# A change to a kernel

A Trainium2 kernel in raw Bass. Each change is traced through the code before it is run; then its result is given, and at the end why.

## The inputs

From the reference program:

~~~python
kernel_name = 'mk_seq_postln_d2_jaxref_r8_37b009'
~~~

The reference program's inputs, by name, type and shape:

~~~text
L0_attn_x: float32 [2, 2048, 256]
L0_ffn_gate_W_packed: int32 [2048, 128]
L0_ffn_gate_scales: float32 [2048, 8]
L0_ffn_up_W_packed: int32 [2048, 128]
L0_ffn_up_scales: float32 [2048, 8]
L0_ffn_down_W_packed: int32 [256, 1024]
L0_ffn_down_scales: float32 [256, 64]
L1_attn_W_in: float32 [1156, 256]
L1_attn_W_conv: float32 [640, 1, 4]
L1_attn_b_conv: float32 [640]
L1_attn_dt_bias: float32 [4]
L1_attn_A_log: float32 [4]
L1_attn_D: float32 [4]
L1_attn_norm_w: float32 [512]
L1_attn_W_out: float32 [256, 512]
L1_ffn_w_gate: float32 [256, 1024]
L1_ffn_w_up: float32 [256, 1024]
L1_ffn_w_down: float32 [1024, 256]
~~~

## The kernel

This version passes the check below. Parts that the changes do not touch are left out, as marked.

~~~python
from contextlib import ExitStack
import concourse.bass as bass
from concourse import mybir
ALU = mybir.AluOpType
ACT = mybir.ActivationFunctionType
F32 = mybir.dt.float32
F32R = mybir.dt.float32r
BF16 = mybir.dt.bfloat16
I32 = mybir.dt.int32
AX_X = mybir.AxisListType.X
P = 128
BATCH, SEQ, H = 2, 2048, 256
T = BATCH * SEQ
TOK = 512
NT = TOK // P
GROUPS = T // TOK
GPB = GROUPS // BATCH
KT = H // P
EPS = 1e-5
MLP0 = 2048
NB0 = MLP0 // P
JOBS = 12
D_INNER, D_STATE, HEADS, HEADDIM, TAPS = 512, 64, 4, 128, 4
CONV_DIM = D_INNER + 2 * D_STATE
D_IN = 2 * D_INNER + 2 * D_STATE + HEADS
XB = CONV_DIM // P
MLP1 = 1024
RANK = 4
MB = MLP1 // RANK // P
DT_STEPS = 11
RANK_STEPS = 6
FIX = 5
RES = 4
W1_PIECE = 3 * KT * MLP1 // GROUPS
def exact3(pe, out, w_hi, w_lo, m_hi, m_lo, start, stop, **kw):
    pe.matmul(out, w_hi, m_lo, start=start, stop=False, **kw)
    pe.matmul(out, w_lo, m_hi, start=False, stop=False, **kw)
    return pe.matmul(out, w_hi, m_hi, start=False, stop=stop, **kw)
def build(nc, x_in, xt_in, codes, scales, w_in, conv_w, conv_b, dt_bias, a_log, d_skip, norm_w, w_out, w_mlp1, out):
    ctx = ExitStack()
    with ctx:
        def sb(name, shape, dt, stack=ctx):
            return stack.enter_context(nc.sbuf_tensor(name, shape, dt))
        def sem(name):
            return ctx.enter_context(nc.semaphore(name))
        x2_dram = nc.dram_tensor("x2_scratch", (T, H), F32, kind="Internal").ap()
        x3_dram = nc.dram_tensor("x3_scratch", (T, H), F32, kind="Internal").ap()
        bank = [ctx.enter_context(nc.psum_tensor(f"bank{i}", [P, 512], F32)) for i in range(8)]
# ... lines 49 to 54 stand in the diff
        XBC_LANE = (lane_r, lane_p, lane_r, lane_q, lane_r)
        ACS_LANE = lane_q
        def z_lane(n, t):
            if isinstance(n, int) and n == 0:
                return (lane_p, lane_r, lane_r, lane_p)[t]
            return (lane_q, lane_p, lane_p, lane_p)[t]
        def seg_lane(t, more=True):
            return (lane_r, lane_q, lane_p if more else lane_q, lane_q)[t]
        def turn(n, j):
            return j if isinstance(n, int) and n == 0 else (j + 1) % XB
        X2_AT, XBC_AT = 6, 9
        def early(i):
            return ps_t[i % 2]
        wide_i = sb("wide_i", [P, 3 * P], F32)
        ident = wide_i[:, P:2 * P]
        m_half = sb("m_half", [P, NT], F32)
        eps4 = sb("eps4", [P, NT], F32)
        upto = sb("upto", [P, P], F32)
        below = sb("below", [P, P], F32)
        below_r = sb("below_r", [P, P], F32R)
        ones = sb("ones", [P, D_STATE], F32)
        eps_rms = sb("eps_rms", [P, 1], F32)
        cw = sb("cw", [P, XB, TAPS], F32)
        cb = sb("cb", [P, XB], F32)
        dtb = sb("dtb", [P, HEADS], F32)
        a4 = sb("a4", [P, HEADS], F32)
        d4 = sb("d4", [P, HEADS], F32)
        nw = sb("nw", [P, HEADS], F32)
        tail = sb("tail", [P, BATCH, XB, TAPS - 1], F32)
        hfix = sb("hfix", [P, BATCH, XB, TAPS - 1], F32)
        hpart = sb("hpart", [P, 2, XB, TAPS - 1], F32)
        win_h = sb("win_h", [P, KT, D_IN], F32R)
# ... lines 87 to 111 left out
        soft_wt = sb("soft_wt", [P, BATCH, 2, KT * H], F32R, mlp0)
        nmax = sb("nmax", [P, BATCH, 2], F32, mlp0)
        rsum = sb("rsum", [P, BATCH, 2], F32, mlp0)
        rinv = sb("rinv", [P, BATCH, 2], F32, mlp0)
# ... lines 116 to 136 left out
        at_l = sb("at_l", [P, KT, TOK], F32R, phase_b)
        gl = sb("gl", [P, 2, TOK], F32, phase_b)
        hb = sb("hb", [P, 2, TOK], F32, phase_b)
        hh = sb("hh", [P, 2, TOK], F32R, phase_b)
        hl = sb("hl", [P, 2, TOK], F32R, phase_b)
        yb = sb("yb", [P, NT, H], F32, phase_b)
        phase_b.close()
        mlp0.close()
        w1_h = sb("w1_h", [P, GROUPS, W1_PIECE], F32R)
        w1_l = sb("w1_l", [P, GROUPS, W1_PIECE], F32R)
        phase_c = ExitStack()
        def cs(name, shape, dt=F32):
            return sb(name, shape, dt, phase_c)
        acc = cs("acc", [P, 2, TOK])
        xc = cs("xc", [P, 2, HEADS, TOK])
        w1_raw = cs("w1_raw", [P, W1_PIECE])
        bc = cs("bc", [P, 2, TOK])
        ct = cs("ct", [D_STATE, 2, TOK])
        zs = cs("zs", [P, NT, D_INNER])
        ee = cs("ee", [P, NT, HEADS, P])
        d0 = cs("d0", [P, NT, HEADS])
        dt_rows = cs("dt_rows", [P, TOK])
        dax = cs("dax", [P, NT * HEADS])
        de = cs("de", [P, NT * HEADS])
        du = cs("du", [P, NT * HEADS])
        dl = cs("dl", [P, NT * HEADS])
        um = cs("um", [P, NT * HEADS])
        dl2 = cs("dl2", [P, NT * HEADS])
        drec = cs("drec", [P, NT * HEADS])
        dm1 = cs("dm1", [P, NT * HEADS])
        dm2 = cs("dm2", [P, NT * HEADS])
        dden = cs("dden", [P, NT * HEADS])
# ... lines 169 to 175 stand in the diff
        au_l = cs("au_l", [P, NT, HEADS, P], F32R)
        mm_ = cs("mm_", [P, 2, HEADS, P])
        xtk = cs("xtk", [P, 2, HEADS, HEADDIM])
        bw = cs("bw", [P, 2, HEADS, D_STATE])
        xsd = cs("xsd", [P, 2, HEADS, HEADDIM])
        xd = cs("xd", [P, 2, HEADS, HEADDIM])
        yo = cs("yo", [P, 2, HEADS, HEADDIM])
        gg = cs("gg", [P, 2, D_INNER])
        ss = cs("ss", [P, 2])
# ... lines 185 to 191 stand in the diff
        def ds(name, shape, dt=F32):
            return sb(name, shape, dt, phase_d)
        dg = ds("dg", [P, 2, TOK])
        dh = ds("dh", [P, MB, RANK, TOK])
        dab = ds("dab", [P, MB, RANK, TOK])
        beats = ds("beats", [P, 6, TOK], BF16)
        rank = ds("rank", [P, RANK, TOK], BF16)
        dhh = ds("dhh", [P, MB, RANK, TOK], F32R)
        dhl = ds("dhl", [P, MB, RANK, TOK], F32R)
        res = ds("res", [P, RES, NT, H])
        phase_d.close()
        s_const = sem("constants_ready")
        s_x = [sem(f"x_loaded{i}") for i in range(GROUPS)]
        s_w = [sem(f"codes_loaded{i}") for i in range(2)]
        s_xs_free = sem("xs_free")
        s_xs_hi = sem("xs_hi_ready")
        s_xs_lo = sem("xs_lo_ready")
        s_sc_mm = sem("scores_done")
        s_nmax = sem("score_max_ready")
        s_exp = sem("score_exp_ready")
        s_rinv = sem("softmax_sum_inverted")
        s_soft = sem("softmax_ready")
        s_smt = sem("softmax_transposed")
        s_swh = sem("softmax_hi_ready")
        s_swl = sem("softmax_lo_ready")
        s_deq = sem("dequant_steps_dve")
        s_wf = sem("weights_f32_ready")
        s_whi = sem("weights_hi_ready")
        s_wlo = sem("weights_lo_ready")
        s_xg = sem("front_x_loaded")
        s_xt_hi = sem("xt_hi_ready")
# ... lines 223 to 257 left out
        c_acs = sem("decay_sums_done")
        c_ea = sem("decays_ready")
# ... lines 260 to 278 left out
        c_m = sem("mixing_ready")
        c_xtk = sem("x_tok_ready")
        c_xd = sem("x_skip_ready")
        c_yoff = sem("y_off_done")
# ... lines 283 to 285 left out
        c_yo = sem("y_off_scaled")
# ... lines 287 to 342 left out
        FROM_1 = [s_y, c_xtk, c_gm, c_bw, c_yo, c_g1, c_ds, c_y3, c_ss, c_rr, c_yo2, d_y]
        FROM_16 = [s_x2st, d_st, *c_x3st]
        @block.sync
        def _(sp):
# ... lines 347 to 397 left out
            def store_x3(b, i, half, k):
                sp.wait_ge(c_x3, k + 2)
                sp.dma_start(x3_rows[b * GPB + i, :, 2 * half:2 * half + 2], y3[:, 2 * half:2 * half + 2]).then_inc(c_x3st[half], 16)
            def step(s, b, i, more):
# ... lines 402 to 405 left out
                elif b == 0:
                    for half in range(2):
                        sp.wait_ge(c_x3st[half], 16 * s + 16)
# ... lines 409 to 420 left out
            for half in range(2):
                sp.wait_ge(c_x3st[half], 16 * GROUPS + 16)
# ... lines 423 to 437 left out
        def _(pool):
# ... lines 439 to 444 left out
            pool.memset(ones[:], 1.0).then_inc(s_const, 1)
# ... lines 446 to 461 left out
            def inv_std(f, mv_, ve_, r_, s_in, s_out):
                pool.wait_ge(s_in, 2 * NT * (f + 1))
                pool.tensor_tensor(ve_[:], mv_[:, :, 1], eps4[:], ALU.add).then_inc(s_out, 1)
# ... lines 465 to 475 left out
            for k in range(HEADS):
                pool.tensor_scalar(wo_raw[:, k], wo_raw[:, k], nw[:, k:k + 1], float(D_INNER) ** 0.5, ALU.mult,
                                   ALU.mult).then_inc(c_wcs, 1)
# ... lines 479 to 488 left out
            def halo_terms(n, b):
# ... lines 490 to 492 left out
                pool.tensor_tensor(hfix[:, b], tail[:, b], weight[0], ALU.mult).then_inc(c_fix, 1)
                pool.tensor_tensor(hpart[:, 0, :, 0:2], tail[:, b, :, 1:3], weight[1], ALU.mult).then_inc(c_fix, 1)
                pool.tensor_tensor(hpart[:, 1, :, 0:1], tail[:, b, :, 2:3], weight[2], ALU.mult).then_inc(c_fix, 1)
                pool.wait_ge(c_fix, FIX * n + 2)
                pool.tensor_tensor(hfix[:, b, :, 0:2], hfix[:, b, :, 0:2], hpart[:, 0, :, 0:2], ALU.add).then_inc(c_fix, 1)
                pool.wait_ge(c_fix, FIX * n + 4)
                pool.tensor_tensor(hfix[:, b, :, 0:1], hfix[:, b, :, 0:1], hpart[:, 1, :, 0:1], ALU.add).then_inc(c_fix, 1)
# ... lines 500 to 503 left out
            def rates_split(n):
                pool.wait_ge(c_dtc, DT_STEPS * (n + 1))
                pool.wait_ge(c_seg, NT * n)
                pool.tensor_tensor(adt_h[:], adt[:], ones[:, 0:NT * HEADS].rearrange("p (t h) -> p t h", h=HEADS),
                                   ALU.mult).then_inc(c_ahl, 1)
                pool.wait_ge(c_ahl, 2 * n + 1)
                pool.tensor_tensor(adt_l[:], adt[:], adt_h[:].bitcast(F32), ALU.subtract).then_inc(c_ahl, 1)
                pool.wait_ge(c_ahl, 2 * n + 2)
            def masked_decay(n, t):
                mask = upto[:].unsqueeze(1).broadcast_to([P, HEADS, P])
                pool.tensor_tensor(au_h[:, t], mask, adt_h[:, t].bitcast(F32).unsqueeze(2).broadcast_to([P, HEADS, P]),
                                   ALU.mult).then_inc(c_au, 1)
                pool.tensor_tensor(au_l[:, t], mask, adt_l[:, t].unsqueeze(2).broadcast_to([P, HEADS, P]),
                                   ALU.mult).then_inc(c_au, 1)
            def inv_std_chunk(k, c):
                pool.wait_ge(c_ln3, 2 * k + 2)
                pool.tensor_tensor(ve[:, c:c + 1], mv[:, c, 1:2], eps4[:, 0:1], ALU.add).then_inc(c_ln3r, 1)
# ... lines 521 to 524 left out
                pool.tensor_tensor(nmr[:, c:c + 1], nmr[:, c:c + 1], rstd[:, c:c + 1], ALU.mult).then_inc(c_ln3r, 1)
            def inv_rms(k, u):
                pool.wait_ge(c_ss, k + 1 + 1)
                pool.wait_ge(c_y3, (k if isinstance(k, int) and k == 0 else k - 1) + 1)
                pool.tensor_tensor(rr[:, u:u + 1], ss[:, u:u + 1], eps_rms[:], ALU.add).then_inc(c_rr, 1)
                pool.wait_ge(c_rr, 2 * k + 1 + 1)
                pool.tensor_tensor(rr[:, u:u + 1], rr[:, u:u + 1], m_half[:, 0:1], ALU.pow).then_inc(c_rr, 1)
            def x_skip(k, u):
# ... lines 533 to 535 left out
                pool.tensor_tensor(xd[:, u], xtk[:, u], d4[:].unsqueeze(2).broadcast_to([P, HEADS, P]),
                                   ALU.mult).then_inc(c_xd, 1)
            def y_off_skip(k, u):
                pool.wait_ge(c_yo, k + 1 + 1)
                pool.wait_ge(c_xd, k + 1)
                pool.tensor_tensor(xd[:, u], yo[:, u], xd[:, u], ALU.add).then_inc(c_yo2, 1)
            def gate_rows(k, u, c):
                pool.wait_ge(c_g1, k + 1 + 1)
                pool.wait_ge(c_zs, k + 1)
                pool.tensor_tensor(gg[:, u], gg[:, u], zs[:, c], ALU.mult).then_inc(c_g, 1)
# ... lines 546 to 590 left out
            pool.memset(state[:], 0.0).then_inc(c_st, 1)
# ... lines 592 to 612 left out
        def _(act):
            def copy(dst, src):
                return act.activation(dst, src, ACT.Copy)
# ... lines 616 to 626 left out
            def score_exp(b):
                act.wait_ge(s_nmax, b + 1)
                for i in range(2):
                    act.activation(soft(b)[:, i], scores_of(b)[:, i * H:(i + 1) * H], ACT.Exp, bias=nmax[:, b, i:i + 1],
# ... lines 631 to 683 left out
            act.activation(a4[:], a4[:], ACT.Exp).then_inc(c_a4, 1)
# ... lines 685 to 696 left out
            def xbc_in(n, b, j, place=None, in_xc=False):
                src, at = place if place is not None else XBC_LANE[j], turn(n, j)
                act.wait_ge(c_xbc, XB * n + at + 1)
                if place is None:
                    act.wait_ge(c_silu, XB * n + max(at - 1, 0))
                act.wait_ge(c_fix, FIX * (n + 1))
                copy(tail[:, b, j], src[:, TOK - TAPS + 1:])
                act.activation(xc[:, b, j] if in_xc else acc[:, at % 2], src[:], ACT.Identity, bias=cb[:, j:j + 1],
                               scale=cw[:, j, TAPS - 1:TAPS]).then_inc(c_xin, 1)
            def conv_silu(n, b, j, in_xc=False):
                at = turn(n, j)
                act.wait_ge(c_cv, TAPS * (XB * n + at + 1))
                act.activation(xc[:, b, j] if j < HEADS else bc[:, b], xc[:, b, j] if in_xc else acc[:, at % 2],
                               ACT.Silu).then_inc(c_silu, 1)
            def z_silu(n, t):
                act.wait_ge(c_zp, NT * n + t + 1)
                if not isinstance(n, int) or n > 0:
                    act.wait_ge(c_g, NT * n + t - 3)
                act.activation(zs[:, t], z_lane(n, t)[:], ACT.Silu).then_inc(c_zs, 1)
            def x2_hi(n, k):
                act.wait_ge(c_t, KT * n + k + 1)
                copy(xt_h[:, k], T_LANE[k][:]).then_inc(c_xth, 1)
            def dt_keep(n):
                act.wait_ge(c_dtp, n + 1)
                copy(dt_rows[:], DT_LANE[:]).then_inc(c_dtk, 1)
            def dt_exp(n):
                act.wait_ge(c_dtc, DT_STEPS * n + 2)
                act.activation(de[:], dax[:], ACT.Exp).then_inc(c_dta, 1)
            def dt_ln(n):
                act.wait_ge(c_dtc, DT_STEPS * n + 3)
                act.activation(dl[:], du[:], ACT.Ln).then_inc(c_dta, 1)
# ... lines 728 to 734 stand in the diff
                    act.wait_ge(c_bw, NT * n + t - 2)
                act.wait_ge(c_seg, NT * n + t + 1)
                act.activation(ee[:, t].rearrange("p h l -> p (h l)"), seg_lane(t, more)[:], ACT.Exp).then_inc(c_e, 1)
            def g_hi(k, u):
                act.wait_ge(c_gT, k + 1)
                copy(gt_h[:, u].rearrange("p h t -> p (h t)"), ps_g[:]).then_inc(c_gth, 1)
            def ln3_apply(k, c):
                act.wait_ge(c_ln3r, 4 * k + 4)
                act.activation(y3[:, c], y3[:, c], ACT.Identity, bias=nmr[:, c:c + 1],
                               scale=rstd[:, c:c + 1]).then_inc(c_x3, 1)
            def y_off(s, b, k, c, u):
# ... lines 746 to 752 stand in the diff
                act.wait_ge(c_tr, k + 1)
                if not isinstance(k, int) or k > 1:
                    act.wait_ge(c_xd, k - 1)
                copy(xtk[:, u].rearrange("p h d -> p (h d)"), ps_x[:]).then_inc(c_xtk, 1)
            def x_times_dt(n, b, k, c, u):
                act.wait_ge(c_tr, k + 1)
                act.wait_ge(c_dtc, DT_STEPS * n + 10)
                if not isinstance(k, int) or k > 1:
                    act.wait_ge(c_y, k - 1)
                    act.wait_ge(c_ds, k)
                for h in range(HEADS):
                    x = act.activation(xsd[:, u, h], ps_x[:, h * HEADDIM:(h + 1) * HEADDIM], ACT.Copy,
                                       scale=dtv[:, b, c, h:h + 1])
                x.then_inc(c_xsd, 1)
            def square(k, u):
                act.wait_ge(c_g, k + 1)
                act.wait_ge(c_ss, k + 1)
                act.wait_ge(c_rr, 2 * k + 1)
                act.activation(yo[:, u].rearrange("p h d -> p (h d)"), gg[:, u], ACT.Square, accum_out=ss[:, u:u + 1]).then_inc(c_ss, 1)
            def mlp1_high(s):
                act.wait_ge(c_w1r, 16 * (s + 1))
                copy(w1_h[:, s], w1_raw[:]).then_inc(c_w1h, 1)
            def keep_rest(s, b, k):
                act.wait_ge(c_y3, k + 2 + 1)
                copy(rest[:], xg[:, b, 2:]).then_inc(c_rest, 1)
            def x3_first(k):
                act.wait_ge(d_t, k + 1)
                copy(xt_h[:, k], bank[k][:]).then_inc(d_th, 1)
            def step(s, b, i, nxt):
                k = NT * s
                before = not isinstance(s, int) or s > 0
# ... lines 784 to 928 left out
        def _(dve):
            def dequant(j):
# ... lines 931 to 940 left out
                for nib in range(2):
                    if j > 0:
                        dve.wait_ge(s_wlo, 2 * (j - 1) + nib + 1)
                    dve.scalar_tensor_tensor(wf[:, nib], mag[:, nib].bitcast(F32), 2.0 ** 126, sc[:, u],
                                             ALU.mult, ALU.mult).then_inc(s_wf, 1)
# ... lines 946 to 955 left out
            def softmax_scale(b):
# ... lines 957 to 959 left out
                for i in range(2):
                    w = dve.scalar_tensor_tensor(soft(b)[:, i], soft(b)[:, i], rinv[:, b, i:i + 1],
                                                 wide_i[:, P * (1 - i):P * (1 - i) + H], ALU.mult, ALU.add)
# ... lines 963 to 988 left out
            def ln1_apply(f):
# ... lines 990 to 992 left out
                for t in range(NT):
                    dve.tensor_scalar(x1[:, t], ctx_tile[t], mv[:, t, 0:1], rstd[:, t:t + 1],
                                      ALU.subtract, ALU.mult).then_inc(s_x1, 1)
            def gated(g, n):
                dve.wait_ge(s_gelu, NB0 * g + n + 1)
                dve.wait_ge(s_up, NB0 * g + n + 1)
                dve.tensor_tensor(hb[:, n % 2], gl[:, n % 2], ps_up[n % 2][:], ALU.mult).then_inc(s_h, 1)
# ... lines 1000 to 1002 left out
            def add_x1(g):
                dve.wait_ge(s_down, g + 1)
                dve.wait_ge(s_x1r, g + 1)
                for t in range(NT):
                    dve.tensor_tensor(yb[:, t], down_tile[t], x1_res[:, t], ALU.add).then_inc(s_y, 1)
# ... lines 1008 to 1010 left out
            def ln2_apply(g):
                dve.wait_ge(s_ln2r, 2 * (g + 1))
                if isinstance(g, int) and g == 0:
                    dve.wait_ge(s_smt, BATCH)
                dve.wait_ge(s_x2st, 16 * g + 16)
                for t in range(NT):
                    dve.tensor_scalar(xo[:, t], yb[:, t], mvb[:, t, 0:1], rstdb[:, t:t + 1],
                                      ALU.subtract, ALU.mult).then_inc(s_x2, 1)
# ... lines 1019 to 1071 left out
            def conv(n, b, j, in_xc=False, in_early=False):
# ... lines 1073 to 1077 left out
                dve.tensor_tensor(sums[:, 0:TAPS - 1], sums[:, 0:TAPS - 1], hfix[:, b, j], ALU.add).then_inc(c_cv, 1)
                for tap in range(TAPS - 1):
                    late = TAPS - 1 - tap
                    dve.wait_ge(c_cv, TAPS * (XB * n + at) + tap + 1)
                    dve.scalar_tensor_tensor(sums[:, late:], src[:, 0:TOK - late], cw[:, j, tap:tap + 1], sums[:, late:],
                                             ALU.mult, ALU.add).then_inc(c_cv, 1)
# ... lines 1084 to 1087 left out
            def dt_bias_added(n):
                dve.wait_ge(c_dtt, n + 1)
                dt_done(n, 1, dve.tensor_tensor(d0[:], DT_LANE[:, 0:NT * P].rearrange("p (t h) -> p t h", h=P)[:, :, P - HEADS:],
                                                dtb[:].unsqueeze(1).broadcast_to([P, NT, HEADS]), ALU.add))
                dt_done(n, 2, dve.scalar_tensor_tensor(dax[:], d_flat, -1.0, d_flat, ALU.mult, ALU.min))
            def dt_one_plus(n):
                dve.wait_ge(c_dta, 2 * n + 1)
                dt_done(n, 3, dve.tensor_scalar(du[:], de[:], 1.0, None, ALU.add))
            def dt_ratio(n):
                dt_done(n, 4, dve.tensor_scalar(um[:], du[:], -1.0, None, ALU.add))
                dt_done(n, 5, dve.scalar_tensor_tensor(dden[:], um[:], 0.0, um[:], ALU.is_equal, ALU.add))
                dt_done(n, 6, dve.reciprocal(drec[:], dden[:]))
                dt_done(n, 7, dve.tensor_tensor(dm1[:], de[:], drec[:], ALU.mult))
            def dt_and_rate(n, b):
                dve.wait_ge(c_dta, 2 * n + 2)
                dt_done(n, 8, dve.scalar_tensor_tensor(dl2[:], um[:], 0.0, dl[:], ALU.is_equal, ALU.add))
                dt_done(n, 9, dve.tensor_tensor(dm2[:], dm1[:], dl2[:], ALU.mult))
                dt_done(n, 10, dve.scalar_tensor_tensor(dtv[:, b].rearrange("p t h -> p (t h)"), d_flat, 0.0, dm2[:],
                                                        ALU.max, ALU.add))
                if not isinstance(n, int) or n > 0:
                    dve.wait_ge(c_acs, n)
                dt_done(n, 11, dve.scalar_tensor_tensor(adt[:], dtv[:, b], -1.0, a4[:].unsqueeze(1).broadcast_to([P, NT, HEADS]),
                                                        ALU.mult, ALU.mult))
# ... lines 1111 to 1113 left out
            def c_rows(n, b):
                dve.wait_ge(c_silu, XB * n + turn(n, HEADS) + 1)
                dve.tensor_copy(ct[:, b], bc[D_STATE:2 * D_STATE, b]).then_inc(c_ct, 1)
# ... lines 1117 to 1119 left out
                        gt_h[:, u].rearrange("p h t -> p (h t)")).then_inc(c_gtl, 1)
            def add_out(s, b, k, c, u):
                dve.wait_ge(c_o, k + 1)
                dve.wait_ge(c_rr, 2 * (k + 1) + 1)
                if isinstance(k, int) and k == 0:
                    dve.wait_ge(s_x2st, 16 * GROUPS + 16)
                if c % 2 == 0:
                    dve.wait_ge(c_x3st[c // 2], 16 * s + 16)
                if c == 2:
                    dve.wait_ge(c_rest, s + 1)
                dve.scalar_tensor_tensor(y3[:, c], ps_g[:, 0:H], rr[:, u:u + 1], xg[:, b, c] if c < 2 else rest[:, c - 2],
                                         ALU.mult, ALU.add).then_inc(c_y3, 1)
            def rows_stats(k, c):
                dve.wait_ge(c_y3, k + 2)
                dve.bn_stats(st6[:, c], y3[:, c]).then_inc(c_ln3, 1)
                dve.wait_ge(c_ln3, 2 * k + 1)
                dve.sem_inc(s_seen, 1)
                dve.bn_aggr(mv[:, c], st6[:, c]).then_inc(c_ln3, 1)
            def cb_mask(k):
                dve.wait_ge(c_G, k + 1)
                dve.tensor_tensor(small[:, P:2 * P], small[:, P:2 * P], upto[:], ALU.mult).then_inc(c_gm, 1)
            def b_weighted(k, c, u):
                dve.wait_ge(c_G, k + 1)
                dve.wait_ge(c_e, k + 1)
                dve.tensor_tensor(bw[:, u], small[:, 0:D_STATE].unsqueeze(1).broadcast_to([P, HEADS, D_STATE]),
                                  ee[:, c, :, P - 1].unsqueeze(2).broadcast_to([P, HEADS, D_STATE]), ALU.mult).then_inc(c_bw, 1)
            def mixing(k, c, u):
                dve.wait_ge(c_gm, k + 1 + 1)
                dve.wait_ge(c_e, k + 1)
                dve.tensor_tensor(mm_[:, u], ee[:, c], small[:, P:2 * P].unsqueeze(1).broadcast_to([P, HEADS, P]),
                                  ALU.mult).then_inc(c_m, 1)
            def new_state(s, b, k, c):
# ... lines 1152 to 1160 stand in the diff
                dve.wait_ge(c_yo2, k + 1 + 1)
                dve.tensor_tensor(gg[:, u], ps_y[:], xd[:, u].rearrange("p h d -> p (h d)"), ALU.add).then_inc(c_g1, 1)
            def x3_first_lo(j):
                dve.wait_ge(d_th, j + 1)
                lo_part(xt_l[:, j], bank[j][:], xt_h[:, j]).then_inc(d_tl, 1)
            def step(s, b, i, nxt):
                k = NT * s
                before = not isinstance(s, int) or s > 0
                n, nb = nxt[:2] if nxt else (None, None)
                cb_mask(k)
                b_weighted(k, 0, 0)
                mixing(k, 0, 0)
                for j in range(KT):
                    x2_lo(n, j) if nxt else x3_first_lo(j)
                if before:
                    g_lo(k - 1, 1)
                new_state(s, b, k, 0)
                cb_mask(k + 1)
                b_weighted(k + 1, 1, 1)
                mixing(k + 1, 1, 1)
                y_sum(k, 0)
                if nxt:
                    conv(n, nb, 4)
                if before:
                    add_out(s, 1 - b, k - 1, 3, 1)
                if nxt:
                    dt_bias_added(n)
                cb_mask(k + 2)
                if before:
                    rows_stats(k - 1, 3)
                mixing(k + 2, 2, 0)
                if nxt:
# ... lines 1193 to 1225 left out
                if nxt:
                    c_rows(n, nb)
# ... lines 1228 to 1235 left out
            c_rows(0, 0)
# ... lines 1237 to 1242 left out
            def gated1(m, mb, r, up):
                dve.wait_ge(d_silu, RANK * m + r + 1)
                dve.wait_ge(d_up, RANK * m + r + 1)
                dve.tensor_tensor(dh[:, mb, r], dg[:, r % 2], up[:], ALU.mult).then_inc(d_mul, 1)
# ... lines 1247 to 1261 left out
            def add_ranks(m):
                dve.wait_ge(d_cmp, len(PAIRS) * (m + 1))
                dve.tensor_tensor(rank[:, 0:2], beats[:, 1:4:2], beats[:, 2:5:2], ALU.add).then_inc(d_add, 1)
                dve.tensor_tensor(rank[:, 2:4], beats[:, 1:3], beats[:, 3:5], ALU.add).then_inc(d_add, 1)
                dve.wait_ge(d_add, RANK_STEPS * m + 1)
                dve.tensor_tensor(rank[:, 0], rank[:, 0], beats[:, 0], ALU.add).then_inc(d_add, 1)
# ... lines 1268 to 1270 left out
                dve.tensor_tensor(rank[:, 3], beats[:, 5], rank[:, 3], ALU.add).then_inc(d_add, 1)
            def keep(m, mb, r):
                dve.wait_ge(d_add, RANK_STEPS * m + 3 + r)
                value, op = KEEP[r]
                dve.scalar_tensor_tensor(dab[:, mb, r], rank[:, r], value, dh[:, mb, r], op, ALU.mult).then_inc(d_sel, 1)
# ... lines 1276 to 1288 left out
            def add_x3(g):
                dve.wait_ge(d_down, g + 1)
                if isinstance(g, int) and g == 0:
                    for half in range(2):
                        dve.wait_ge(c_x3st[half], 16 * GROUPS + 16)
                else:
                    dve.wait_ge(d_st, 16 * g + 16)
                for t in range(NT):
                    dve.tensor_tensor(dy[:, t], down_tile[t], res[:, g & RES - 1, t], ALU.add).then_inc(d_y, 1)
# ... lines 1298 to 1300 left out
            def normalise(g):
                dve.wait_ge(d_lnr, 2 * (g + 1))
                for t in range(NT):
                    dve.tensor_scalar(dy[:, t], dy[:, t], mv[:, t, 0:1], rstd[:, t:t + 1], ALU.subtract,
                                      ALU.mult).then_inc(d_out, 1)
# ... lines 1306 to 1336 left out
        def _(pe):
            pe.wait_ge(s_const, 11)
            def scores(f):
                b, u = f // GPB, f % 2
                pe.wait_ge(s_xs_lo, f + 1)
                for t in range(NT):
                    for i in range(2):
                        mm = exact3(pe, scores_of(b)[:, i * H:(i + 1) * H], xs[:, u, t, i * P:i * P + P],
# ... lines 1345 to 1347 left out
                mm.then_inc(s_xs_free, 1)
# ... lines 1349 to 1351 left out
            def softmax_transpose(b):
                pe.wait_ge(s_soft, b + 1)
                for k in range(KT):
                    for i in range(2):
                        mm = pe.transpose(ps_t[1][:, k * H + i * P:k * H + i * P + P], soft(b)[:, i, k * P:k * P + P], ident)
                mm.then_inc(s_smt, 1)
            ctx_tile = [ps_t[t // 2][:, t % 2 * H:t % 2 * H + H] for t in range(NT)]
            down_tile = [ps_down[t // 2][:, t % 2 * H:t % 2 * H + H] for t in range(NT)]
            def context(f, b):
# ... lines 1361 to 1364 left out
                for t in range(NT):
                    for k in range(KT):
                        mm = exact3(pe, ctx_tile[t], xt_h[:, k, t * P:t * P + P], xt_l[:, k, t * P:t * P + P],
                                    soft_wt[:, b, 0, k * H:k * H + H], soft_wt[:, b, 1, k * H:k * H + H],
                                    start=k == 0, stop=k == KT - 1)
                    mm.then_inc(s_ctx, 1)
            def x1_transpose(f):
                pe.wait_ge(s_x1, NT * (f + 1))
                for k in range(KT):
                    for t in range(NT):
                        mm = pe.transpose(ps_t[k][:, t * P:t * P + P],
                                          x1[:, t].rearrange("p (m k) -> p k m", k=KT)[:, k], ident)
                    mm.then_inc(s_at_t, 1)
            def gate_or_up(ps, which, g, n):
# ... lines 1379 to 1383 left out
                for k in range(KT):
                    if which == 0 and n == 0:
                        pe.wait_ge(s_at_lo, KT * g + k + 1)
                    mm = exact3(pe, ps[n % 2][:], w0_hi(piece)[:, k, col:col + P], w0_lo(piece)[:, k, col:col + P],
                                at_h[:, k], at_l[:, k], start=k == 0, stop=k == KT - 1)
                return mm
            def down(g, n):
# ... lines 1391 to 1396 left out
                for t in range(NT):
                    mm = exact3(pe, down_tile[t], hh[:, n % 2, t * P:t * P + P], hl[:, n % 2, t * P:t * P + P],
                                w0_hi(piece)[:, nib, col:col + H], w0_lo(piece)[:, nib, col:col + H],
                                start=n == 0 and t % 2 == 0, stop=n == NB0 - 1, skip_group_check=True)
                if n == NB0 - 1:
                    mm.then_inc(s_down, 1)
# ... lines 1403 to 1441 left out
            def x2_transpose(n, b, i, place, between=None):
                pe.wait_ge(c_xg[b], 16 * (i + 1))
                for k in range(KT):
                    if between is not None and k == 1:
                        between()
                    if between is not None:
                        pe.wait_ge(c_zs, NT * n - 1 + k)
                    for t in range(NT):
                        mm = pe.transpose(place(k)[:, t * P:(t + 1) * P], xg[:, b, t, k * P:(k + 1) * P], ident)
                    mm.then_inc(c_t, 1)
            def in_proj(n, j, place):
                cols = slice(D_INNER + j * P, D_INNER + (j + 1) * P)
                for k in range(KT):
                    mm = exact3(pe, place[:], win_h[:, k, cols], win_l[:, k, cols], xt_h[:, k], xt_l[:, k],
                                start=k == 0, stop=k == KT - 1)
                mm.then_inc(c_xbc, 1)
            def tok_proj(ps, t, cols):
                for k in range(KT):
                    mm = exact3(pe, ps, xt_h[:, k, t * P:(t + 1) * P], xt_l[:, k, t * P:(t + 1) * P],
                                win_h[:, k, cols], win_l[:, k, cols], start=k == 0, stop=k == KT - 1)
                return mm
            def z_proj(n, t):
                if isinstance(n, int) and n == 0:
                    if t == 2:
                        pe.wait_ge(c_zs, 2)
                    if t == 3:
                        pe.wait_ge(c_dtc, 1)
                elif t == 0:
                    pe.wait_ge(c_e, NT * n)
                elif t == 1:
                    pe.wait_ge(c_cv, TAPS * (XB * n + 3))
                else:
                    pe.wait_ge(c_zs, NT * n + t)
                tok_proj(z_lane(n, t)[:], t, slice(0, D_INNER)).then_inc(c_zp, 1)
            def decay_sums(n):
                pe.wait_ge(c_cv, TAPS * XB * (n + 1))
# ... lines 1478 to 1484 stand in the diff
                elif t == 0:
                    pe.wait_ge(c_cv, TAPS * (XB * n + 4))
                elif t == 1:
                    pe.wait_ge(c_ea, 2 * (n + 1))
                elif t == 2 and more:
                    pe.wait_ge(c_xtl, KT * (n + 1) + 1)
                else:
                    pe.wait_ge(c_e, NT * n + (2 if more or t == 2 else 3))
                pe.wait_ge(c_au, 2 * (NT * n + t + 1))
                pe.matmul(seg_lane(t, more)[:], below_r[:], au_h[:, t].rearrange("p h l -> p (h l)"), start=True, stop=False)
                pe.matmul(seg_lane(t, more)[:], below_r[:], au_l[:, t].rearrange("p h l -> p (h l)"),
                          start=False, stop=True).then_inc(c_seg, 1)
            def in_proj_at(n, j):
                pe.wait_ge(c_xtl, KT * (n + 1))
                if j == 0:
                    pe.wait_ge(c_cv, TAPS * (XB * n + 1))
                elif j == 1:
                    pe.wait_ge(c_dtc, DT_STEPS * n + 1)
                elif j == 2:
                    pe.wait_ge(c_cv, TAPS * (XB * n + 2))
                elif j == 3:
                    pe.wait_ge(c_zs, NT * n + 1)
                in_proj(n, j, XBC_LANE[j])
            def x2_turn(n, b, i, k):
                pe.wait_ge(c_xg[b], 16 * (i + 1))
                if k == 0:
                    pe.wait_ge(c_zs, NT * n)
                else:
                    pe.wait_ge(c_e, NT * (n - 1) + 1)
                for t in range(NT):
                    mm = pe.transpose(T_LANE[k][:, t * P:(t + 1) * P], xg[:, b, t, k * P:(k + 1) * P], ident)
                mm.then_inc(c_t, 1)
            def dt_proj(nxt):
# ... lines 1518 to 1521 left out
                cols = slice(D_IN - P, D_IN)
                for k in range(KT):
                    mm = exact3(pe, DT_LANE[:], win_h[:, k, cols], win_l[:, k, cols], xt_h[:, k], xt_l[:, k],
                                start=k == 0, stop=k == KT - 1)
                mm.then_inc(c_dtp, 1)
            def dt_transpose(n):
                pe.wait_ge(c_dtk, n + 1)
                for t in range(NT):
                    mm = pe.transpose(DT_LANE[:, t * P:(t + 1) * P], dt_rows[:, t * P:(t + 1) * P],
                                      wide_i[:, P:2 * P])
                mm.then_inc(c_dtt, 1)
            def g_transpose(k, u):
                pe.wait_ge(c_g, k + 1)
                pe.wait_ge(c_y3, k + 1)
                for h in range(HEADS):
                    mm = pe.transpose(ps_g[:, h * P:(h + 1) * P], gg[:, u, h * P:(h + 1) * P], ident)
                mm.then_inc(c_gT, 1)
            def out_proj(k, u):
                pe.wait_ge(c_gtl, k + 1)
                for h in range(HEADS):
                    mm = exact3(pe, ps_g[:, 0:H], gt_h[:, u, h], gt_l[:, u, h], wo_h[:, h], wo_l[:, h],
                                start=h == 0, stop=h == HEADS - 1)
                mm.then_inc(c_o, 1)
            w1h, w1l = (w[:].rearrange("p a b -> p (a b)") for w in (w1_h, w1_l))
            def x3_transpose(g, place):
                pe.wait_ge(d_x, 16 * (g + 1))
                pe.wait_ge(d_tl, KT * g)
                for k in range(KT):
                    for t in range(NT):
                        mm = pe.transpose(place[k][:, t * P:(t + 1) * P], xg[:, 0, t, k * P:(k + 1) * P], ident)
                    mm.then_inc(d_t, 1)
            def gate_and_up(m, mb, r, g, gate, up):
                for which, ps, s_ in ((0, gate, d_gate), (1, up, d_up)):
                    for k in range(KT):
                        if which == 0 and mb == 0 and r == 0:
                            pe.wait_ge(d_tl, KT * g + k + 1)
                        at = ((which * MB + mb) * RANK + r) * KT * P + k * P
                        mm = exact3(pe, ps[:], w1h[:, at:at + P], w1l[:, at:at + P], xt_h[:, k], xt_l[:, k],
                                    start=k == 0, stop=k == KT - 1)
                    mm.then_inc(s_, 1)
            def x_token_major(k, b, c):
                pe.wait_ge(c_xtk, k + 1)
                pe.wait_ge(c_yo, k + 1)
                for h in range(HEADS):
                    mm = pe.transpose(ps_x[:, h * P:(h + 1) * P], xc[:, b, h, c * P:(c + 1) * P], ident)
                mm.then_inc(c_tr, 1)
            def scores_cb(k, b, c):
                cols = slice(c * P, (c + 1) * P)
                pe.wait_ge(c_gm, k + 1)
                pe.wait_ge(c_bw, k + 1)
                pe.wait_ge(c_m, k)
                pe.matmul(small[:, P:2 * P], bc[0:D_STATE, b, cols], ct[:, b, cols], start=True, stop=True)
                pe.transpose(small[:, 0:D_STATE], bc[0:D_STATE, b, cols],
                             wide_i[0:D_STATE, P:P + D_STATE]).then_inc(c_G, 1)
            def y_off(k, b, c):
                cols = slice(c * P, (c + 1) * P)
                pe.wait_ge(c_st, k + 1)
# ... lines 1579 to 1592 stand in the diff
                pe.wait_ge(c_xsd, k + 1)
                pe.wait_ge(c_g1, k + 1)
                for h in range(HEADS):
                    mm = pe.matmul(ps_y[:, h * HEADDIM:(h + 1) * HEADDIM], mm_[:, u, h], xsd[:, u, h],
                                   start=True, stop=True)
                mm.then_inc(c_y, 1)
            def mlp1_first(c):
                if c > 0:
                    pe.wait_ge(d_mul, c)
                gate_and_up(0, 0, c, 0, bank[0], bank[1])
            def step(s, b, i, nxt):
                k = NT * s
                before = not isinstance(s, int) or s > 0
                n, nb, ni = nxt if nxt else (None, None, None)
                pe.wait_ge(c_silu, XB * s + turn(s, HEADS) + 1)
                pe.wait_ge(c_ct, s + 1)
                y_off(k, b, 0)
                if nxt:
                    x2_turn(n, nb, ni, 0)
                scores_cb(k, b, 0)
                if nxt:
                    x2_turn(n, nb, ni, 1)
                else:
                    pe.wait_ge(c_zs, NT * GROUPS)
                    pe.wait_ge(c_e, NT * s + 1)
                    x3_transpose(0, bank)
                if before:
                    g_transpose(k - 1, 1)
                segment_sums(s, 1)
                state_add(k, 0)
                y_diag(k, 0)
                segment_sums(s, 2, nxt is not None)
# ... lines 1625 to 1689 left out
            z_proj(0, 2)
            z_proj(0, 3)
            segment_sums(0, 0)
            decay_sums(0)
            pe.wait_ge(s_y, NT * GROUPS + 1)
            pe.wait_ge(c_silu, HEADS)
            x_token_major(0, 0, 0)
            for_groups(step)(pe)
            g_transpose(NT * GROUPS - 1, 1)
            out_proj(NT * GROUPS - 1, 1)
            def down1(m, mb, r, g):
                pe.wait_ge(d_lo, RANK * m + r + 1)
                if mb == 0 and r == 0:
                    pe.wait_ge(d_y, NT * g + 1)
                at = 2 * KT * MLP1 + (mb * RANK + r) * H
                for t in range(NT):
                    mm = exact3(pe, down_tile[t], dhh[:, mb, r, t * P:(t + 1) * P], dhl[:, mb, r, t * P:(t + 1) * P],
                                w1h[:, at:at + H], w1l[:, at:at + H], start=mb == 0 and r == 0 and t % 2 == 0,
                                stop=mb == MB - 1 and r == RANK - 1, skip_group_check=True)
                if mb == MB - 1 and r == RANK - 1:
                    mm.then_inc(d_down, 1)
            def unit(m, mb, g, downs=True, front=None):
                m_is_1 = isinstance(m, int) and m == 1
                for r in range(RANK):
                    pe.wait_ge(d_mul, RANK if m_is_1 and r == 0 else RANK * m + r - 1)
                    gate_and_up(m, mb, r, g, ps_gate[r % 2], ps_up[r % 2])
                    if m_is_1 and r == RANK - 1:
                        pe.wait_ge(c_y3, NT * GROUPS + 1)
                        pe.wait_ge(c_st, NT * GROUPS + 1)
                    if front is not None and r == (RANK - 1 if m_is_1 else 1):
                        x3_transpose(front, ps_t)
# ... lines 1721 to 1730 stand in the diff
            with pe.Fori(2, GROUPS - 1) as g:
                unit(MB * g, 0, g)
                unit(MB * g + 1, 1, g, front=g + 1)
            unit(MB * GROUPS - 2, 0, GROUPS - 1)
            unit(MB * GROUPS - 1, 1, GROUPS - 1)
            for m in range(MB * GROUPS - 2, MB * GROUPS):
                for r in range(RANK):
                    down1(m, m % MB, r, GROUPS - 1)
_INS = ["x", "xt", "codes", "scales", "w_in", "conv_w", "conv_b", "dt_bias", "a_log", "d_skip", "norm_w", "w_out",
        "w_mlp1"]
def layout(i):
    import numpy as np
    def by_block(a):
        return a.reshape(a.shape[0], 8, P, 2).transpose(0, 1, 3, 2).reshape(a.shape[0], 4, 512)
    g, u = (by_block(i[f"L0_ffn_{n}_W_packed"].T) for n in ("gate", "up"))
    gs, us = (by_block(i[f"L0_ffn_{n}_scales"].T) for n in ("gate", "up"))
    d = i["L0_ffn_down_W_packed"].T.reshape(4, 2, P, H).transpose(2, 0, 1, 3).reshape(P, 4, 512)
    ds = i["L0_ffn_down_scales"].T.reshape(4, 2, 8, H).transpose(2, 0, 1, 3).reshape(8, 4, 512)
    return {
        "x": i["L0_attn_x"].reshape(T, H),
        "xt": i["L0_attn_x"].reshape(T, H).T,
        "codes": np.stack([g, u, d], 2).reshape(P, JOBS, 512).transpose(1, 0, 2),
        "scales": np.stack([gs, us, ds], 2).reshape(8, JOBS, 512).transpose(1, 0, 2).repeat(P // 8, axis=1),
        "w_in": i["L1_attn_W_in"].T.reshape(KT, P, D_IN).transpose(1, 0, 2),
        "conv_w": i["L1_attn_W_conv"].reshape(XB, P, TAPS).transpose(1, 0, 2),
        "conv_b": i["L1_attn_b_conv"].reshape(XB, P).T,
        "dt_bias": i["L1_attn_dt_bias"].reshape(1, HEADS),
        "a_log": i["L1_attn_A_log"].reshape(1, HEADS),
        "d_skip": i["L1_attn_D"].reshape(1, HEADS),
        "norm_w": i["L1_attn_norm_w"].reshape(HEADS, HEADDIM).T,
        "w_out": i["L1_attn_W_out"].T.reshape(HEADS, HEADDIM, H).transpose(1, 0, 2),
# ... lines 1762 to 1766 left out
def kernel(**inputs):
# ... lines 1768 to 1780 left out
    return r.results[0]["out_0"].reshape(BATCH, SEQ, H)
~~~

## The check

Each version is built for the chip and then run in the instruction-level simulator with its race detector on. The run must end, and the outputs must be finite and agree with the reference within bounds. A version can fail by a data race, a semaphore race, a deadlock, NaN or inf, wrong values, a read of memory that it has not written, or a refusal by the build. The simulator fills memory that was never written with NaN and refuses most reads of bytes that still belong to an earlier tile.

## Change 1, to the kernel above

~~~diff
--- before.py
+++ after.py
@@ -49,6 +49,10 @@
         ps_gate, ps_up, ps_down, ps_t = bank[0:2], bank[2:4], bank[4:6], bank[6:8]
         small, ps_y, ps_yoff, ps_ds, ps_g = bank[2], bank[4], bank[5], bank[6], bank[7]
         ps_x = ps_yoff
+        HALF = HEADS // 2 * HEADDIM
+        yoff_of = (ps_yoff[:, 0:HALF], small[:, HALF:2 * HALF])
+        def rows_of(half):
+            return slice(half * D_STATE, (half + 1) * D_STATE)
         lane_p, lane_q, lane_r = bank[0], bank[3], bank[1]
         T_LANE = (lane_p, lane_r)
         DT_LANE = lane_p
@@ -169,7 +173,7 @@
         dtv = cs("dtv", [P, 2, NT, HEADS])
         adt = cs("adt", [P, NT, HEADS])
         ea = cs("ea", [P, 2, NT, HEADS])
-        et = cs("et", [D_STATE, 2, NT, HEADS])
+        et = cs("et", [P, 2, NT, HEADS // 2])
         adt_h = cs("adt_h", [P, NT, HEADS], F32R)
         adt_l = cs("adt_l", [P, NT, HEADS])
         au_h = cs("au_h", [P, NT, HEADS, P], F32R)
@@ -185,7 +189,7 @@
         rr = cs("rr", [P, 2])
         gt_h = cs("gt_h", [P, 2, HEADS, P], F32R)
         gt_l = cs("gt_l", [P, 2, HEADS, P], F32R)
-        state = cs("state", [D_STATE, BATCH, HEADS, HEADDIM])
+        state = cs("state", [P, BATCH, HEADS // 2, HEADDIM])
         rest = cs("rest", [P, 2, H])
         phase_c.close()
         phase_d = ExitStack()
@@ -728,7 +732,7 @@
             def decays(n, b):
                 act.wait_ge(c_acs, n + 1)
                 act.activation(ea[:, b].rearrange("p t h -> p (t h)"), ACS_LANE[:, 0:16], ACT.Exp).then_inc(c_ea, 1)
-                act.activation(et[:, b].rearrange("p t h -> p (t h)"), ACS_LANE[0:D_STATE, 16:32], ACT.Exp).then_inc(c_ea, 1)
+                act.activation(et[:, b].rearrange("p t h -> p (t h)"), ACS_LANE[:, 16:24], ACT.Exp).then_inc(c_ea, 1)
             def segment_exp(n, t, more=True):
                 if not isinstance(n, int) or n > 0:
                     act.wait_ge(c_m, NT * n + t - 3)
@@ -746,7 +750,7 @@
                 act.wait_ge(c_yoff, k + 1)
                 act.wait_ge(c_ea, 2 * (s + 1))
                 for h in range(HEADS):
-                    y = act.activation(yo[:, u, h], ps_yoff[:, h * HEADDIM:(h + 1) * HEADDIM], ACT.Copy,
+                    y = act.activation(yo[:, u, h], yoff_of[h // 2][:, h % 2 * HEADDIM:(h % 2 + 1) * HEADDIM], ACT.Copy,
                                        scale=ea[:, b, c, h:h + 1])
                 y.then_inc(c_yo, 1)
             def x_token_major(k, u):
@@ -1152,9 +1156,9 @@
                 dve.wait_ge(c_ds, k + 1 + 1)
                 dve.wait_ge(c_ea, 2 * (s + 1))
                 dve.wait_ge(c_st, k + 1)
-                for h in range(HEADS):
-                    st = dve.scalar_tensor_tensor(state[:, b, h], state[:, b, h], et[:, b, c, h:h + 1],
-                                                  ps_ds[0:D_STATE, h * HEADDIM:(h + 1) * HEADDIM], ALU.mult, ALU.add)
+                for j in range(HEADS // 2):
+                    st = dve.scalar_tensor_tensor(state[:, b, j], state[:, b, j], et[:, b, c, j:j + 1],
+                                                  ps_ds[:, j * HEADDIM:(j + 1) * HEADDIM], ALU.mult, ALU.add)
                 st.then_inc(c_st, 1)
             def y_sum(k, u):
                 dve.wait_ge(c_y, k + 1)
@@ -1478,7 +1482,9 @@
                 pe.wait_ge(c_dtc, DT_STEPS * (n + 1))
                 flat = adt[:].rearrange("p t h -> p (t h)")
                 pe.matmul(ACS_LANE[:, 0:16], upto[:], flat, start=True, stop=True)
-                pe.matmul(ACS_LANE[0:D_STATE, 16:32], ones[:], flat, start=True, stop=True).then_inc(c_acs, 1)
+                for half in range(2):
+                    mm = pe.matmul(ACS_LANE[rows_of(half), 16:24], ones[:], adt[:, :, 2 * half:2 * half + 2], start=True, stop=True)
+                mm.then_inc(c_acs, 1)
             def segment_sums(n, t, more=True):
                 if t == 0 and isinstance(n, int) and n == 0:
                     pe.wait_ge(c_zs, 3)
@@ -1579,14 +1585,17 @@
                 pe.wait_ge(c_yo, k + 1)
                 pe.wait_ge(c_xtk, k + 1 + 1)
                 pe.wait_ge(c_xsd, k + 1)
-                pe.matmul(ps_yoff[:], ct[:, b, cols], state[:, b].rearrange("p h d -> p (h d)"),
-                          start=True, stop=True).then_inc(c_yoff, 1)
+                for half, c_rows in ((0, ct[:, b, cols]), (1, bc[rows_of(1), b, cols])):
+                    mm = pe.matmul(yoff_of[half], c_rows, state[rows_of(half), b].rearrange("p h d -> p (h d)"),
+                                   start=True, stop=True)
+                mm.then_inc(c_yoff, 1)
             def state_add(k, u):
                 pe.wait_ge(c_xsd, k + 1)
                 pe.wait_ge(c_bw, k + 1 + 1)
-                for h in range(HEADS):
-                    mm = pe.matmul(ps_ds[0:D_STATE, h * HEADDIM:(h + 1) * HEADDIM], bw[:, u, h], xsd[:, u, h],
-                                   start=True, stop=True)
+                for j in range(HEADS // 2):
+                    for half in range(2):
+                        mm = pe.matmul(ps_ds[rows_of(half), j * HEADDIM:(j + 1) * HEADDIM], bw[:, u, 2 * half + j],
+                                       xsd[:, u, 2 * half + j], start=True, stop=True)
                 mm.then_inc(c_ds, 1)
             def y_diag(k, u):
                 pe.wait_ge(c_m, k + 1)
@@ -1721,10 +1730,10 @@
                     if downs:
                         down1(m - 2, mb, r, g - 1)
             pe.wait_ge(c_bw, NT * GROUPS + 1)
+            pe.wait_ge(c_yo, NT * GROUPS + 1)
             pe.wait_ge(c_xtk, NT * GROUPS + 1)
             unit(1, 1, 0, downs=False, front=1)
             pe.wait_ge(c_w1l, GROUPS)
-            pe.wait_ge(c_yo, NT * GROUPS + 1)
             pe.wait_ge(c_g1, NT * GROUPS + 1)
             for m in range(MB, 2 * MB):
                 unit(m, m % MB, m // MB, downs=m >= MB, front=m // MB + 1 if m % MB else None)
~~~

### Trace

1. Hunks in order.
   - Aliases: HALF = 256. `yoff_of` = (bank 5 cols 0:256, bank 2 cols 256:512). `rows_of(0)` = partitions 0:64, `rows_of(1)` = 64:128.
   - `et` becomes [128,2,4,2]; `state` becomes [128,2,2,128].
   - `decays`: the second Exp reads `ACS_LANE[:, 16:24]` in bank 3.
   - ACT `y_off`: heads 0,1 come from bank 5 and heads 2,3 from bank 2.
   - `new_state`: two DVE ops over 128 partitions instead of four over 64.
   - `decay_sums`: two M=64 matmuls replace one, and `c_acs` is still incremented once.
   - PE `y_off`: two K=64 matmuls, one into bank 5 and one into bank 2; one `c_yoff`.
   - `state_add`: four M=64 matmuls into both row halves of bank 6; one `c_ds`.
   - MLP1 start: the `c_yo` wait moves ahead of `unit(1, 1, 0, ...)`.

2. Does the head layout agree everywhere? `state_add` puts head 2*half+j at `rows_of(half)`, columns j*128. `new_state` adds that to `state[:, b, j]`, with scale `et[:, b, c, j]`. In `decay_sums`, half 1 uses `adt[:, :, 2:4]`, so column 2t+j on partitions 64:128 is the sum for head 2+j. That matches "p t h" of `et`. ACT takes head 3 from `yoff_of[1][:, 128:256]`, that is, state rows 64:128 with j=1. The mapping is consistent, and the values follow the old computation.

3. Are the new operands legal? Half 1 of `y_off` uses `bc[64:128]` and `state[64:128]`; both start at partition 64, and the output is 128 x 256 fp32, half a bank. The `ones` matmuls have M=64 with outputs at partitions 0 and 64. Their moving operand is [128,4,2], eight columns against eight output columns. The stepped read stays inside a partition. `new_state` has one PSUM tensor input, and all its operands start at partition 0. `state` shrinks from 2*4*128 to 2*2*128 floats per partition, so space goes down.

4. Initialisation: Pool's `memset(state[:], 0.0)` covers all 128 partitions and gives `c_st` 1, for which `y_off(0)` waits. `et` is written in full by the Exp from 128 rows and 8 columns, all produced by the two matmuls before `c_acs`. One increment on the last matmul covers the pair, because the Trainium skill's TensorE page says matmuls complete in program order. The local PE variable `c_rows` does not touch the DVE function of that name. `c_ea` still gets two increments.

5. Accumulate flags: the extra matmuls with `start=True` clear bits, not data, and every group is one matmul. `small[:, 0:256]` keeps its bytes when `y_off` starts a group in columns 256:512. No value is lost that way.

6. `bc[64:128]` is a new direct PE read. The first `y_off` of a step follows `pe.wait_ge(c_silu, XB * s + turn(s, HEADS) + 1)`, so the silu writing it is done. `scores_cb` already reads the same buffer's rows 0:64 in every chunk, and `bc` alternates by batch. No early read appears.

7. Bank 2 has a new user. Who else touches it? PE `scores_cb` writes `small[:, P:2 * P]` and `small[:, 0:D_STATE]`; DVE `cb_mask` reads and writes it; `b_weighted` and `mixing` read it. ACT `y_off` now reads bank 2 columns 256:512 on all quadrants. The bytes are disjoint, but the bank and the quadrants are the same.

8. Is ACT's read of chunk k ordered against PE's `scores_cb(k)`? Take s=0, k=0. PE issues `y_off(0)`, whose completion gives `c_yoff` = 1, for which ACT's `y_off` waits. PE then runs `x2_turn(n, nb, ni, 0)` and next `scores_cb(0)`, which waits for `c_gm` >= 1, `c_bw` >= 1 and `c_m` >= 0. `c_gm` and `c_bw` stand in FROM_1, so they begin one ahead, and these pass at once. None of them counts ACT's `y_off`. `x2_turn` waits on `c_zs`, a count of gate activations, not of `y_off`. ACT runs four activations from `c_yoff` on, two of them on bank 2. The waits of the next chunk's `scores_cb(1)` do not count it either, so PE may write bank 2 meanwhile.

9. Middle chunk, k=4 (s=1): `scores_cb(4)` waits `c_gm` >= 5, `c_bw` >= 5, `c_m` >= 4, which only say that DVE finished chunk 3. `c_yo` for chunk 4 becomes 6 only after ACT's reads, and `scores_cb` has no wait for it. In the last step (k=60) `nxt` is absent, so `scores_cb(60)` follows `y_off(60)` directly, the tightest case.

10. Does DVE wait? `cb_mask(k)` holds only `dve.wait_ge(c_G, k + 1)`, then reads and writes `small[:, P:2 * P]`. `b_weighted` waits `c_G` and `c_e`; `mixing` waits `c_gm` and `c_e`. Whether `c_e` covers the ACT reads depends on ACT's step order, which is left out. `cb_mask`, however, has no ACT semaphore at all. So a DVE access of bank 2 is also unordered with ACT's read of bank 2.

11. In the former code ACT `y_off` read only bank 5, and the next PE user of bank 5, `x_token_major`, has `pe.wait_ge(c_yo, k + 1)`. Half of the output has been moved out from under that protection. PE `y_off(k+1)` against ACT `y_off(k)` is still closed by `c_yo`.

12. Is PE `y_off(1)` ordered after DVE's chunk 0 reads? It waits `c_st` >= 2, from `new_state(k, 0)`, issued after `mixing(k, 0, 0)` on DVE's in-order queue. That closes it for this chunk. For later chunks the printed DVE order reaches `mixing(k + 2, 2, 0)` without `new_state(k+1)`; the rest is left out, so nothing is claimed.

13. A second bank point: half 1 of `y_off(60)` comes from rows 64:128 and `scores_cb(60)` from rows 0:64, both into bank 2, back to back in the last step. The PSUM page of the Trainium skill says TensorE writes from different row tiles of one tiling mode into one bank and quadrant collide. The split of halves over banks 5 and 2 avoids this inside `y_off`, not against `scores_cb`.

14. MLP1: `unit(1, ...)` writes `ps_up[0]`, bank 2, and the earlier `c_yo` wait covers ACT's last read. `mlp1_first` uses banks 0 and 1. That place is closed.

15. Weighing: layout, values, counts and operand legality hold. The Trainium skill states that two engines on one bank and quadrant collide even at disjoint columns, reads included. ACT's `y_off` read against PE `scores_cb` and DVE `cb_mask` has no ordering semaphore, beginning at the first chunk. No wait cycle is added. The expected first failure is a PSUM bank conflict on bank 2; the remaining doubt is whether the detector orders by bank or only by bytes, since the bytes never overlap.

Verdict before the run: it fails with a data race (chance of passing: 24 in 100).

### Result

The version failed with a data race.

~~~text
PsumBankConflict: PSUM bank conflict (core 0): PE WRITE(bank2) and the earlier PE WRITE(bank2) both use PSUM bank 2, partitions 0-31, and nothing orders them: the earlier instruction is PE instruction #3611 and engine PE is only synchronized with PE instructions through #3609. PSUM collision: two Tensor Engine matmuls from different row tiles (stationary operands at SBUF partitions 64 and 0, tiling mode 64x128) write the same PSUM bank quadrant (partitions 0-127 and 0-127) without ordering. The PE array runs different row tiles of one tiling mode concurrently; on trn2 this is NRT error 1004 (PSUM_COLLISION) at 4 or more fp32 columns per matmul and silently wrong sums at 1-2 columns.
Prior Instruction I-8109 :  PE Matmult out=[dt.float32@bank2_set+256:[[512, 128], [1, 256]]] in=[dt.float32@state_set+32768:[[512, 64], [1, 256]], dt.float32@bc_set+65536:[[1024, 64], [1, 128]]] start_tensor_calc=True stop_tensor_calc=True tile_size=(64, 128) tile_position=(64, 0)  update:S[y_off_done]++1
Current Instruction I-8119 :  PE Matmult wait:S[mixing_ready]>=0 out=[dt.float32@bank2_set+128:[[512, 128], [1, 128]]] in=[dt.float32@ct_set:[[1024, 64], [1, 128]], dt.float32@bc_set:[[1024, 64], [1, 128]]] start_tensor_calc=True stop_tensor_calc=True tile_size=(64, 128) tile_position=(0, 0) 
~~~

## Trying a fix

Step 13 found it: I-8109 is the half 1 matmul of `y_off(0)` (stationary at partition 64), I-8119 `scores_cb(0)` (partition 0, `mixing_ready` >= 0). Bank 2 must lose this user; bank 5, guarded by `c_yo`, can hold both halves if a completion wait parts them.

~~~diff
--- before.py
+++ after.py
@@ -51,5 +51,5 @@
         ps_x = ps_yoff
         HALF = HEADS // 2 * HEADDIM
-        yoff_of = (ps_yoff[:, 0:HALF], small[:, HALF:2 * HALF])
+        yoff_of = (ps_yoff[:, 0:HALF], ps_yoff[:, HALF:2 * HALF])
         def rows_of(half):
             return slice(half * D_STATE, (half + 1) * D_STATE)
@@ -285,4 +285,5 @@
         c_xd = sem("x_skip_ready")
         c_yoff = sem("y_off_done")
+        c_yhalf = sem("y_off_half_done")
         c_y = sem("y_diag_done")
         c_ds = sem("state_add_done")
@@ -1587,6 +1588,10 @@
                 pe.wait_ge(c_xsd, k + 1)
                 for half, c_rows in ((0, ct[:, b, cols]), (1, bc[rows_of(1), b, cols])):
+                    if half == 1:
+                        pe.wait_ge(c_yhalf, k + 1)
                     mm = pe.matmul(yoff_of[half], c_rows, state[rows_of(half), b].rearrange("p h d -> p (h d)"),
                                    start=True, stop=True)
+                    if half == 0:
+                        mm.then_inc(c_yhalf, 1)
                 mm.then_inc(c_yoff, 1)
             def state_add(k, u):
~~~

Bank 2 returns to its former users, which also removes the ACT conflict of steps 8 to 10. In bank 5, `c_yhalf` reaches k + 1 when half 0 of chunk k completes, so the two row tiles are ordered; the producer precedes the wait on PE, so no cycle arises. Half 1 clears only written bits, not half 0's data. One semaphore is added, and left-out lines could still hide a fault in the new layout; both risks look small. Chance of passing: 83 in 100.

The patched version passed the check.

The run confirms that neither the row-tile conflict nor another fault remains in the simulator; the patched version was not run on a chip. It is a cure: `c_yhalf` orders half 0's completion before half 1. It gives up the second output bank and any overlap of the two matmuls. The try's "Bank 2 must lose this user" is stronger than the rule: half 1 may stay in bank 2 if every access of that bank by PE, ACT and DVE is ordered against it and against ACT's read of it. That was not run. Step 13 named only k=60, but the message has k=0. The early `c_yo` wait before `unit(1, 1, 0, downs=False, front=1)` could move back, since bank 2 is no longer read by ACT `y_off`; that was not run.

## Why change 1 failed

The deciding rule is in the message and on the Trainium skill's PSUM page: different row tiles of one tiling mode may not write one bank and quadrant unordered; disjoint columns do not help.

The old `y_off` wrote bank 5 alone, in one matmul of row tile 0, and `c_yo` kept `x_token_major` off that bank until ACT had read it.

By that page a chip is exposed as well: error 1004 at 4 or more fp32 columns, here 256 and 128. Actual overlap at k=0, with transposes between, was not run.

The trace in hindsight. The forecast was right, but step 8 decided it on ACT against PE and step 15 ranked that first; the message's pair appears only as step 13's second point.

Steps 9 and 13 are false in "scores_cb(60)" and "y_off(60)": GROUPS = 4096 / 512 = 8, so the last step has k = 28. The adjacency that step 13 describes belongs there.

The result settles step 15's doubt: the check goes by bank, not bytes. The ACT and DVE races on bank 2 (steps 8, 10) were not reported; the patched version lacks them, since ACT `y_off` no longer reads bank 2 there. Step 10 left `c_e` and step 12 later chunks to left-out lines.

To carry over. When a PE matmul's output moves to another bank, or its operands move to another row tile, list every other PE writer of that bank and quadrant by row tile. Between writers from different row tiles of one tiling mode, find an ordering that rests on the first one's completion. Then find such an ordering between every two different engines that access that bank and quadrant, reads included.
